# Separate completion semaphores for the convolution weight and the output bias loads in a four-chain GNN kernel, with a bias wait on GpSimd

A Trainium2 kernel in raw Bass, reviewed for correctness before it was run.

## The reference

~~~python
import numpy as np
import jax
import jax.numpy as jnp
def _softmax(x, axis=-1):
    return jax.nn.softmax(x, axis=axis)
def _gelu(x):
    return jax.nn.gelu(x, approximate=True)
def _silu(x):
    return jax.nn.silu(x)
def _sigmoid(x):
    return jax.nn.sigmoid(x)
def _layernorm(x, axis=-1, eps=1e-05):
    m = jnp.mean(x, axis=axis, keepdims=True)
    v = jnp.var(x, axis=axis, keepdims=True)
    return (x - m) / jnp.sqrt(v + eps)
def _scatter_add(tgt, idx, src, axis=0):
    return tgt.at[idx].add(src)
def _segment_sum(src, seg, n):
    return jax.ops.segment_sum(src, seg, n)
kernel_name = 'mk_adj_preln_d2_adj_r2_b6dfd7'
def setup_inputs(seed: int=0):
    np.random.seed(seed)
    _w = jnp.asarray
    def _rec_inputs():
        import jax
        import jax.numpy as jnp
        _gk = jax.random.key(seed)
        x = 7.22e-05 + 1 * jax.random.normal(jax.random.fold_in(_gk, 1), (32, 256, 128), jnp.float32)
        _a = jax.random.bernoulli(jax.random.fold_in(_gk, 2), 0.015625, (32, 256, 256))
        _af = _a.astype(jnp.float32)
        adj = _af
        _nm = jnp.ones((32, 256), dtype=bool)
        nodemask = jnp.where(_nm, 1.0, 0.0).astype(jnp.float32)
        return (x, adj, nodemask)
    x, adj, nodemask = _rec_inputs()
    def _L0_gnn_setup():
        import jax, jax.numpy as jnp
        import numpy as np
        B, N, D, C, L = (64, 256, 128, 128, 5)
        EDGE_P = 0.02
        def _gru_cell(m, h, w_ih, w_hh, b_ih, b_hh):
            gi = m @ w_ih.T + b_ih
            gh = h @ w_hh.T + b_hh
            i_r, i_z, i_n = jnp.split(gi, 3, axis=-1)
            h_r, h_z, h_n = jnp.split(gh, 3, axis=-1)
            r = jax.nn.sigmoid(i_r + h_r)
            z = jax.nn.sigmoid(i_z + h_z)
            n = jnp.tanh(i_n + r * h_n)
            return (1.0 - z) * n + z * h
        key = jax.random.key(seed)
        ks = jax.random.split(key, 8)
        x = jax.random.normal(ks[0], (B, N, D), dtype=jnp.float32)
        adj = (jax.random.uniform(ks[1], (B, N, N)) < EDGE_P).astype(jnp.float32)
        mask = jnp.ones((B, N), dtype=jnp.float32)
        s = 1.0 / np.sqrt(C).astype(np.float32)
        weight = jax.random.uniform(ks[2], (L, C, C), minval=-s, maxval=s, dtype=jnp.float32)
        w_ih = jax.random.uniform(ks[3], (3 * C, C), minval=-s, maxval=s, dtype=jnp.float32)
        w_hh = jax.random.uniform(ks[4], (3 * C, C), minval=-s, maxval=s, dtype=jnp.float32)
        b_ih = jax.random.uniform(ks[5], (3 * C,), minval=-s, maxval=s, dtype=jnp.float32)
        b_hh = jax.random.uniform(ks[6], (3 * C,), minval=-s, maxval=s, dtype=jnp.float32)
        return dict(x=x, adj=adj, mask=mask, weight=weight, w_ih=w_ih, w_hh=w_hh, b_ih=b_ih, b_hh=b_hh)
    _L0_gnn_all = _L0_gnn_setup()
    _L0_gnn_in = {k: v for k, v in _L0_gnn_all.items() if k in ('weight', 'w_ih', 'w_hh', 'b_ih', 'b_hh')}
    del _L0_gnn_all
    def _L1_gnn_setup():
        import jax, jax.numpy as jnp
        import numpy as np
        B, N, C_IN, C_OUT = (8, 1024, 128, 128)
        key = jax.random.key(seed)
        k1, k2, k3 = jax.random.split(key, 3)
        x = jax.random.normal(k1, (B, N, C_IN), dtype=jnp.float32)
        adj = jax.random.uniform(k2, (B, N, N), dtype=jnp.float32)
        limit = float(np.sqrt(6.0 / (C_IN + C_OUT)))
        weight = jax.random.uniform(k3, (C_IN, C_OUT), minval=-limit, maxval=limit, dtype=jnp.float32)
        bias = jnp.zeros((C_OUT,), dtype=jnp.float32)
        return {'x': x, 'adj': adj, 'weight': weight, 'bias': bias}
    _L1_gnn_all = _L1_gnn_setup()
    _L1_gnn_in = {k: v for k, v in _L1_gnn_all.items() if k in ('weight', 'bias')}
    del _L1_gnn_all
    return {'x': x, 'adj': adj, 'nodemask': nodemask, 'L0_gnn_weight': _L0_gnn_in['weight'], 'L0_gnn_w_ih': _L0_gnn_in['w_ih'], 'L0_gnn_w_hh': _L0_gnn_in['w_hh'], 'L0_gnn_b_ih': _L0_gnn_in['b_ih'], 'L0_gnn_b_hh': _L0_gnn_in['b_hh'], 'L1_gnn_weight': _L1_gnn_in['weight'], 'L1_gnn_bias': _L1_gnn_in['bias']}
def reference(x, adj, nodemask, L0_gnn_weight, L0_gnn_w_ih, L0_gnn_w_hh, L0_gnn_b_ih, L0_gnn_b_hh, L1_gnn_weight, L1_gnn_bias):
    import jax
    import jax.numpy as jnp
    def _L0_gnn_ref(x, adj, mask, weight, w_ih, w_hh, b_ih, b_hh):
        import jax, jax.numpy as jnp
        import numpy as np
        B, N, D, C, L = (64, 256, 128, 128, 5)
        EDGE_P = 0.02
        def _gru_cell(m, h, w_ih, w_hh, b_ih, b_hh):
            gi = m @ w_ih.T + b_ih
            gh = h @ w_hh.T + b_hh
            i_r, i_z, i_n = jnp.split(gi, 3, axis=-1)
            h_r, h_z, h_n = jnp.split(gh, 3, axis=-1)
            r = jax.nn.sigmoid(i_r + h_r)
            z = jax.nn.sigmoid(i_z + h_z)
            n = jnp.tanh(i_n + r * h_n)
            return (1.0 - z) * n + z * h
        A = (adj != 0).astype(x.dtype)
        h = x
        for l in range(weight.shape[0]):
            m = jnp.einsum('bnd,de->bne', h, weight[l])
            agg = jnp.einsum('bij,bid->bjd', A, m)
            h = _gru_cell(agg, h, w_ih, w_hh, b_ih, b_hh)
        return h * mask[..., None]
    def _L1_gnn_ref(x, adj, weight, bias):
        import jax, jax.numpy as jnp
        import numpy as np
        B, N, C_IN, C_OUT = (8, 1024, 128, 128)
        d_inv_sqrt = (jnp.sum(adj, axis=-1) + 1e-05) ** (-0.5)
        adj_norm = d_inv_sqrt[..., :, None] * adj * d_inv_sqrt[..., None, :]
        support = jnp.einsum('bni,io->bno', x, weight)
        return jnp.einsum('bnm,bmo->bno', adj_norm, support) + bias
    h = jnp.maximum(_layernorm(x, axis=-1), 0.0)
    x = x + _L0_gnn_ref(h, adj, nodemask, L0_gnn_weight, L0_gnn_w_ih, L0_gnn_w_hh, L0_gnn_b_ih, L0_gnn_b_hh)
    h = jnp.maximum(_layernorm(x, axis=-1), 0.0)
    x = x + _L1_gnn_ref(h, adj, L1_gnn_weight, L1_gnn_bias)
    return x
_drawn_inputs = setup_inputs
def setup_inputs(seed=0):
    import zlib
    import numpy as np
    out = dict(_drawn_inputs(seed))
    spreads = {'L1_gnn_bias': (0.0, 2.0)}
    factors = {}
    for name, (base, spread) in spreads.items():
        noise = np.random.default_rng([zlib.crc32(name.encode()), seed]).standard_normal(out[name].shape)
        drawn = base * np.exp(spread * noise) if base else spread * noise
        out[name] = jnp.asarray(drawn.astype(out[name].dtype))
    for name, factor in factors.items():
        out[name] = (out[name] * factor).astype(out[name].dtype)
    return out
~~~

## The kernel before

This version failed with a semaphore race:

~~~text
SemaphoreRace: Activation (I-3551) waits for semaphore $123 in_bias >= 16, which can be met by SP (I-61) (incremented it to 16) and also by SP (I-68) (incremented it to 80): on hardware the wait may pass after either.
~~~

Parts that the change does not touch are left out, as marked.

~~~python
import concourse.bass as bass
from concourse import mybir
from contextlib import ExitStack
def build(nc, x, adj, nodemask, w_msg, w_ih, w_hh, b_ih, b_hh, w_conv, b_conv, out):
    F32 = mybir.dt.float32
    F32R = mybir.dt.float32r
    ALU = mybir.AluOpType
    ACT = mybir.ActivationFunctionType
    AX = mybir.AxisListType
    B, N, D = x.shape
    L = w_msg.shape[0]
    P = 128
    K = N // P
    GB = 2
    T = GB * K
    COLS = T * P
    CH = 4
    ROUNDS = B // (GB * CH)
    STEPS = L * CH
    LAST = (L - 1) * CH
    ALL = STEPS * ROUNDS
    EPS = 1e-5
    NQ = 3
# ... lines 24 to 27 left out
    with ctx:
        def sb(name, shape, dt=F32):
            return ctx.enter_context(nc.sbuf_tensor(name, shape, dt))
        def per_chain(name, shape, dt=F32, n=CH):
            return [sb(f"{name}{i}", shape, dt) for i in range(n)]
        def bank(name):
            return ctx.enter_context(nc.psum_tensor(name, [P, COLS], F32))
        def sem(name):
            return ctx.enter_context(nc.semaphore(name))
        ident = sb("ident", [P, P])
        minus_half = sb("minus_half", [P, 2 * T])
        eps = sb("eps", [P, 2 * T])
        zero = sb("zero", [P, T])
        w_conv_f = sb("w_conv_f", [P, P])
        n_mask_rows = B * K
        small_rows = sb("small_rows", [n_mask_rows + 2 * NQ, P])
        small_cols = sb("small_cols", [P, n_mask_rows + 2 * NQ])
        mask_cols = small_cols[:, 0:n_mask_rows]
        b_ih_cols = small_cols[:, n_mask_rows:n_mask_rows + NQ]
        b_hh_cols = small_cols[:, n_mask_rows + NQ:n_mask_rows + 2 * NQ]
        b_rz = sb("b_rz", [P, 2])
        b_out = sb("b_out", [P, T, P])
        u_hi = sb("u_hi", [P, L, NQ * P], F32R)
        u_lo = sb("u_lo", [P, L, NQ * P], F32R)
        v_hi = sb("v_hi", [P, NQ * P], F32R)
        v_lo = sb("v_lo", [P, NQ * P], F32R)
        c_hi = sb("c_hi", [P, P], F32R)
        c_lo = sb("c_lo", [P, P], F32R)
        h = per_chain("h", [P, COLS])
        h_hi = per_chain("h_hi", [P, COLS], F32R)
        h_lo = per_chain("h_lo", [P, COLS], F32R)
        h_end_all = sb("h_end_all", [P, CH * COLS])
        h_end = [h_end_all[:, c * COLS:(c + 1) * COLS] for c in range(CH)]
        n_hi = per_chain("n_hi", [P, T, P], F32R)
        n_lo = per_chain("n_lo", [P, T, P], F32R)
        edge = per_chain("edge", [P, T, N], F32R)
        h0 = per_chain("h0", [P, T, P])
        adj_a = per_chain("adj_a", [P, T, N], n=2)
        adj_b = per_chain("adj_b", [P, T, N])
        x2 = per_chain("x2", [P, T, P])
        h2_all = sb("h2_all", [P, 2 * COLS])
        h2 = [h2_all[:, i * COLS:(i + 1) * COLS].rearrange("p (t d) -> p t d", t=T) for i in range(2)]
        h2_hi = per_chain("h2_hi", [P, T, P], F32R)
        h2_lo = per_chain("h2_lo", [P, T, P], F32R)
        at_hi = per_chain("at_hi", [P, GB, K, N], F32R)
        at_lo = per_chain("at_lo", [P, GB, K, N], F32R)
        g_hi, g_lo = ([a[c][:, 0, :, :].rearrange("p k n -> p (k n)") for c in range(CH)] for a in (at_hi, at_lo))
        W3 = NQ * P
        w_ih_rows = h_end_all[:, 0:W3].rearrange("p (q e) -> p q e", q=NQ)
        w_hh_rows = h_end_all[:, W3:2 * W3].rearrange("p (q e) -> p q e", q=NQ)
        w_ih_t = h_end_all[:, 2 * W3:3 * W3]
        w_msg_rows = h_end_all[:, 3 * W3:3 * W3 + L * P].rearrange("p (l e) -> p l e", l=L)
        w_msg_t = h2_all[:, 0:L * P]
        p_hi = per_chain("p_hi", [P, COLS], F32R, n=2)
        p_lo = per_chain("p_lo", [P, COLS], F32R, n=2)
        r_g = per_chain("r_g", [P, COLS], n=2)
        z_g = per_chain("z_g", [P, COLS], n=2)
        cand = per_chain("cand", [P, COLS], n=2)
        zh = per_chain("zh", [P, COLS], n=2)
        st1 = per_chain("st1", [P, T, 6])
        st2 = per_chain("st2", [P, T, 6])
        mv1 = per_chain("mv1", [P, 2, T])
        mv2 = per_chain("mv2", [P, 3, T])
        spare, spare_act = sb("spare", [P, 1]), sb("spare_act", [P, 1])
        inv1 = per_chain("inv1", [P, T])
        inv2 = per_chain("inv2", [P, 2 * T])
        inv2d = per_chain("inv2d", [P, T])
        shift1 = per_chain("shift1", [P, T])
        shift2 = per_chain("shift2", [P, T])
        ps_hn = [bank("ps_hn0"), bank("ps_hn1")]
        ps_r, ps_z, ps_in, ps_p, ps_t, ps_x = (bank(n) for n in ("ps_r", "ps_z", "ps_in", "ps_p", "ps_t", "ps_x"))
        in_x1 = [sem(f"in_x1_{c}") for c in range(CH)]
        in_a1 = [sem(f"in_a1_{c}") for c in range(CH)]
        in_x2 = [sem(f"in_x2_{c}") for c in range(CH)]
        in_a2 = [sem(f"in_a2_{c}") for c in range(CH)]
        stored = [sem(f"stored_{c}") for c in range(CH)]
        in_w, in_msg, in_small, in_bias = sem("in_w"), sem("in_msg"), sem("in_small"), sem("in_bias")
        t_ready, p_ready, r_ready, z_ready, gates_ready = (
            sem(n) for n in ("t_ready", "p_ready", "r_ready", "z_ready", "gates_ready"))
        hend_t, adj_t, g_ready, y_ready = (sem(n) for n in ("hend_t", "adj_t", "g_ready", "y_ready"))
        t_hi, p_split_hi, r_done, z_done, n_done = (
            sem(n) for n in ("t_hi", "p_split_hi", "r_done", "z_done", "n_done"))
        h_hi_done = sem("h_hi_done")
        n_hi_first = sem("n_hi_first")
        h0_done, ln2_done, adj_summed = sem("h0_done"), sem("ln2_done"), sem("adj_summed")
        h2_hi_done, at_hi_done, g_hi_done, y_done = (
            sem(n) for n in ("h2_hi_done", "at_hi_done", "g_hi_done", "y_done"))
        t_lo, p_split_lo, rhn_done, cand_done, zn_done, h_done = (
            sem(n) for n in ("t_lo", "p_split_lo", "rhn_done", "cand_done", "zn_done", "h_done"))
        st1_done, mv1_done, edge_done = (
            sem(n) for n in ("st1_done", "mv1_done", "edge_done"))
        x2_done, st2_done, mv2_done, at_lo_done, g_lo_done = (
            sem(n) for n in ("x2_done", "st2_done", "mv2_done", "at_lo_done", "g_lo_done"))
        zh_done = sem("zh_done")
        h_lo_done = sem("h_lo_done")
        h_first, n_lo_first, ve1_done, inv1_done, ve2_done, inv2_done, x3_done, h2_lo_done, out_done = (
            sem(n) for n in ("h_first", "n_lo_first", "ve1_done", "inv1_done", "ve2_done", "inv2_done",
                             "x3_done", "h2_lo_done", "out_done"))
        inv2d_done = sem("inv2d_done")
        mi1_done, shift1_done, mi2_done, shift2_done = (
            sem(n) for n in ("mi1_done", "shift1_done", "mi2_done", "shift2_done"))
        ident0, ident_done, const_done = sem("ident0"), sem("ident_done"), sem("const_done")
        wt_ready, wt_act, wt_dve, u_ready, u_hi_done, u_lo_done = (
            sem(n) for n in ("wt_ready", "wt_act", "wt_dve", "u_ready", "u_hi_done", "u_lo_done"))
        def slots(at, d):
            out = {}
            for c, k in enumerate(at):
                out.setdefault(k, []).append((c, d))
            return out
        def joined(*parts):
            out = {}
            for part in parts:
                for k, work in part.items():
                    out.setdefault(k, []).extend(work)
            return out
        CONV = {k: [(p[0], int(p[1]), int(p[2]), -1)] for k, p in enumerate(
            "h00 a00 h10 a01 h20 a10 h30 a11 a20 a21 a30 a31 g00 g10 y00 g20 y10 g30 y20 y30".split())}
        def products(text):
            out = {}
            for word in text.split():
                k, p = word.split(":")
                out.setdefault(int(k), []).append((p[0], int(p[1]), int(p[2]), 0 if p.endswith("'") else -1))
            return out
        CONV_LAST_MID = products("1:a00 2:a10 3:a11 4:a21 5:a30 9:g10 11:g20 13:g30 "
                                 "14:a00' 15:a01' 16:a11' 17:a21' 18:a31'")
        CONV_LAST = products("0:h00 1:a01 2:h10 3:a20 4:h20 5:a31 6:h30 7:g00 11:y00 12:y10 13:y20 14:y30 "
                             "15:a10' 16:a20' 17:a30' 18:h00' 19:h10'")
        CONV_END = products("0:h20 1:h30 2:g00 3:g10 4:y00 5:g20 6:y10 7:g30 8:y20 9:y30")
        STEADY = dict(
            conv=CONV, conv_mid={}, banks=[ps_x],
            sum_adj=slots([0, 1, 2, 4], -1), stats2=slots([2, 4, 6, 8], -1), norm2=slots([3, 5, 7, 9], -1),
            split2=slots([6, 8, 10, 12], -1), split2_lo=slots([6, 8, 10, 12], -1), bias=slots([5, 7, 9, 11], -1),
            stats1=slots([12, 14, 15, 17], 1), norm1=slots([13, 15, 16, 18], 1), edges=slots([16, 17, 18, 19], 1))
        START = dict(STEADY, stats1=slots([14, 16, 18, 19], 1), norm1=slots([17, 18, 19], 1),
                     edges=slots([17, 18], 1))
        FIRST = dict(STEADY, norm1=joined(STEADY["norm1"], {0: [(3, 0)]}),
                     edges=joined(STEADY["edges"], {0: [(2, 0)], 1: [(3, 0)]}))
        LAST_ROUND = dict(STEADY, conv=CONV_LAST, conv_mid=CONV_LAST_MID,
                          sum_adj=joined(STEADY["sum_adj"], slots([12, 13, 15, 16], 0)),
                          stats2=joined(STEADY["stats2"], {19: [(0, 0)]}))
        END = dict(STEADY, conv=CONV_END, banks=[ps_x, ps_r, ps_z, ps_in], sum_adj={},
                   stats2={0: [(1, -1)], 1: [(2, -1)], 2: [(3, -1)]}, norm2=slots([0, 1, 2, 3], -1),
                   split2=slots([0, 1, 2, 3], -1), split2_lo=slots([2, 3, 4, 5], -1), bias=slots([1, 2, 3, 4], -1))
        class Round:
            def __init__(self, eng, r, first=None, last=None):
                self.eng, self.r = eng, r
                self.least, self.most = (r, r) if first is None else (first, last)
                self.base, self.counts, self.seen = {}, {}, {}
                self.end = self.least == ROUNDS
                self.plan = {-1: START, 0: FIRST, ROUNDS - 1: LAST_ROUND, ROUNDS: END}.get(self.least, STEADY)
                self.products = [p for k in range(STEPS)
                                 for p in self.work("conv_mid", k) + self.work("conv", k)]
            def work(self, name, k):
                return [w for w in self.plan[name].get(k, []) if self.group(w[-1])]
            def bank(self, product):
                banks = self.plan["banks"]
                return banks[self.products.index(product) % len(banks)]
            def before(self, product):
                i = self.products.index(product) - len(self.plan["banks"])
                return self.products[i] if i >= 0 else None
            def step(self, k):
                return 0 <= self.least * STEPS + k and self.most * STEPS + k < ALL
            def group(self, d):
                return 0 <= self.least + d and self.most + d < ROUNDS
            def value(self, per_round, count):
                if isinstance(self.r, int):
                    return self.r * per_round + count
                assert self.least * per_round + count > 0, (per_round, count)
                if per_round not in self.base:
                    self.base[per_round] = self.eng.snap(self.r * per_round)
                key = per_round, count
                if key not in self.counts:
                    self.counts = {key: self.eng.snap(self.base[per_round] + count)}
                return self.counts[key]
            def wait(self, s, per_round, count):
                if self.most * per_round + count > 0 and count > self.seen.get(id(s), (s, count - 1))[1]:
                    self.seen[id(s)] = s, count
                    self.eng.wait_ge(s, self.value(per_round, count))
        UNITS = [15, 16, 17, 18, 18]
        def rounds(eng, body):
            body(Round(eng, -1))
            body(Round(eng, 0))
            with eng.Fori(1, ROUNDS - 1) as r:
                body(Round(eng, r, 1, ROUNDS - 2))
            body(Round(eng, ROUNDS - 1))
            body(Round(eng, ROUNDS))
        block = ctx.enter_context(nc.Block())
        @block.sync
        def _(sp):
            sp.dma_start(w_ih_rows, w_ih.rearrange("(q p) e -> p q e", p=P)).then_inc(in_w, 16)
            sp.dma_start(w_hh_rows, w_hh.rearrange("(q p) e -> p q e", p=P)).then_inc(in_w, 16)
            sp.dma_start(w_msg_rows, w_msg.rearrange("l d e -> d l e")).then_inc(in_msg, 16)
            def body(q):
                r = q.r
                if q.group(+1):
                    for c in range(CH):
                        q.wait(h_first, CH, c + 1)
                        sp.dma_start(h0[c][:], x_v[(r + 1) * CH + c]).then_inc(in_x1[c], 16)
                        if q.least == -1 and c == 0:
                            sp.dma_start(small_rows[0:n_mask_rows, :],
                                         nodemask.rearrange("b (k p) -> (b k) p", p=P)).then_inc(in_small, 16)
                            sp.dma_start(small_rows[n_mask_rows:n_mask_rows + NQ, :],
                                         b_ih.rearrange("(q p) -> q p", p=P)).then_inc(in_small, 16)
                            sp.dma_start(small_rows[n_mask_rows + NQ:n_mask_rows + 2 * NQ, :],
                                         b_hh.rearrange("(q p) -> q p", p=P)).then_inc(in_small, 16)
                        if q.least == -1 and c == 1:
                            sp.dma_start(w_conv_f[:], w_conv).then_inc(in_bias, 16)
                        if c < 2:
                            q.wait(edge_done, CH, CH + c - 1)
                            sp.dma_start(adj_a[c][:], adj_v[(r + 1) * CH + c]).then_inc(in_a1[c], 16)
                if q.least == -1:
                    for t in range(T):
                        sp.dma_start(b_out[:, t, :],
                                     b_conv.rearrange("(o d) -> o d", o=1).broadcast_to((P, P))).then_inc(in_bias, 16)
                if q.group(0):
                    for c in range(CH):
                        q.wait(at_lo_done, GB * CH, -GB * CH + GB * (c + 1))
                        sp.dma_start(adj_b[c][:], adj_v[r * CH + c]).then_inc(in_a2[c], 16)
                if q.group(+1):
                    for c in range(2, CH):
                        q.wait(edge_done, CH, CH + c - 1)
                        sp.dma_start(adj_a[c - 2][:], adj_v[(r + 1) * CH + c]).then_inc(in_a1[c], 16)
                for c in range(CH + 1):
                    if q.group(-1) and c < CH:
                        q.wait(out_done, CH, -CH + c + 1)
                        sp.dma_start(out_v[(r - 1) * CH + c], x2[c][:]).then_inc(stored[c], 16)
                    if q.group(0) and c > 0:
                        q.wait(stored[c - 1], 16, 0)
                        sp.dma_start(x2[c - 1][:], x_v[r * CH + c - 1]).then_inc(in_x2[c - 1], 16)
            rounds(sp, body)
            for c in range(CH):
                sp.wait_ge(stored[c], 16 * ROUNDS)
        @block.tensor
        def _(pe):
            pe.wait_ge(ident_done, 1)
            pe.wait_ge(in_w, 32)
            for i in range(NQ):
                nc.tensor.transpose(ps_r[:, i * P:(i + 1) * P], w_ih_rows[:, i, :], ident[:])
            for i in range(NQ):
                last = nc.tensor.transpose(ps_z[:, i * P:(i + 1) * P], w_hh_rows[:, i, :], ident[:])
            last.then_inc(wt_ready, 1)
            pe.wait_ge(in_msg, 16)
            for l in range(L):
                ps = ps_in if l < 4 else ps_p
                last = nc.tensor.transpose(ps[:, l % 4 * P:(l % 4 + 1) * P], w_msg_rows[:, l, :], ident[:])
            last.then_inc(wt_ready, 1)
            pe.wait_ge(wt_act, 2)
            pe.wait_ge(wt_dve, 1)
            for l in range(L):
                if l >= 2:
                    pe.wait_ge(u_lo_done, l - 1)
                nc.tensor.matmul(ps_hn[l % 2][:, 0:NQ * P], w_msg_t[:, l * P:(l + 1) * P], w_ih_t,
                                 start=True, stop=True).then_inc(u_ready, 1)
                if l == 1:
                    pe.wait_ge(in_small, 48)
                    n = n_mask_rows + 2 * NQ
                    nc.tensor.transpose(ps_t[:, 0:n], small_rows[:], ident[0:n, 0:n]).then_inc(wt_ready, 1)
            def mm3(o, w_hi, w_lo, m_hi, m_lo, start, stop):
                nc.tensor.matmul(o, w_hi, m_hi, start=start, stop=False)
                nc.tensor.matmul(o, w_hi, m_lo, start=False, stop=False)
                return nc.tensor.matmul(o, w_lo, m_hi, start=False, stop=stop)
            def gate_h(o, i, c, stop):
                w = slice(i * P, (i + 1) * P)
                return mm3(o[:], v_hi[:, w], v_lo[:, w], h_hi[c][:], h_lo[c][:], True, stop)
            def gate_m(o, i, l, k, start):
                w = slice(i * P, (i + 1) * P)
                return mm3(o[:], u_hi[:, l, w], u_lo[:, l, w], p_hi[k % 2][:], p_lo[k % 2][:], start, True)
            def hn_and_r(q, k):
                l, c = k // CH, k % CH
                if l:
                    q.wait(h_hi_done, LAST, k - CH + 1)
                    q.wait(h_lo_done, LAST, k - CH + 1)
                else:
# ... lines 301 to 375 left out
                                                   h_end[c][:, t * P:(t + 1) * P], ident[:])
                    last.then_inc(hend_t, 1)
                elif kind == "a":
                    q.wait(in_a2[c], 16, 16 * (d + 1))
                    for i in range(K):
                        for n in range(K):
                            last = nc.tensor.transpose(
                                ps[:, i * N + n * P:i * N + (n + 1) * P],
                                adj_b[c][:, b * K + n, i * P:(i + 1) * P], ident[:])
                    last.then_inc(adj_t, 1)
                elif kind == "g":
                    q.wait(h2_hi_done, CH, CH * d + c + 1)
                    q.wait(h2_lo_done, CH, CH * d + c + 1)
                    q.wait(at_hi_done, GB * CH, GB * (CH * d + c + 1))
                    q.wait(at_lo_done, GB * CH, GB * (CH * d + c + 1))
                    for b in range(GB):
                        for i in range(K):
                            last = mm3(ps[:, b * N:(b + 1) * N],
                                       h2_hi[c][:, b * K + i, :], h2_lo[c][:, b * K + i, :],
                                       at_hi[c][:, b, i, :], at_lo[c][:, b, i, :], i == 0, i == K - 1)
                    last.then_inc(g_ready, 1)
                else:
                    q.wait(g_hi_done, CH, CH * d + c + 1)
                    q.wait(g_lo_done, CH, CH * d + c + 1)
                    for t in range(T):
                        w = slice(t * P, (t + 1) * P)
                        last = mm3(ps[:, w], g_hi[c][:, w], g_lo[c][:, w], c_hi[:], c_lo[:], True, True)
                    last.then_inc(y_ready, 1)
            pe.wait_ge(wt_dve, 3)
            def body(q):
                if q.least == 0:
                    pe.wait_ge(u_hi_done, L)
                    pe.wait_ge(u_lo_done, L)
                for k in range(STEPS):
                    if q.step(k):
                        hn_and_r(q, k)
                    if q.step(k + 1):
                        aggregate(q, k + 1)
                    for product in q.work("conv_mid", k):
                        second_conv(q, product)
                    if q.step(k):
                        z_and_in(q, k)
                    for product in q.work("conv", k):
                        second_conv(q, product)
                    if q.step(k + 2):
                        transposes(q, k + 2)
                if q.least == 0:
                    pe.wait_ge(wt_act, 3)
                    pe.wait_ge(wt_dve, 5)
            rounds(pe, body)
        @block.scalar
        def _(act):
            act.wait_ge(const_done, 4)
            nc.scalar.activation(spare_act[:], spare_act[:], ACT.Sigmoid)
            act.wait_ge(wt_ready, 1)
            nc.scalar.activation(v_hi[:], ps_z[:, 0:NQ * P], ACT.Copy).then_inc(wt_act, 1)
            act.wait_ge(wt_ready, 2)
            nc.scalar.activation(w_msg_t[:, 0:COLS], ps_in[:], ACT.Copy)
            nc.scalar.activation(w_msg_t[:, COLS:L * P], ps_p[:, 0:L * P - COLS], ACT.Copy).then_inc(wt_act, 1)
            def weights(k):
                for l in range(L):
                    if UNITS[l] == k:
                        act.wait_ge(u_ready, l + 1)
                        nc.scalar.activation(u_hi[:, l, :], ps_hn[l % 2][:, 0:NQ * P],
                                             ACT.Copy).then_inc(u_hi_done, 1)
                if k == STEPS - 1:
                    act.wait_ge(in_bias, 16)
                    nc.scalar.activation(c_hi[:], w_conv_f[:], ACT.Copy).then_inc(wt_act, 1)
                    act.wait_ge(wt_dve, 4)
            def hi(dst, src):
                return nc.scalar.activation(dst, src, ACT.Copy)
            def leave(q, product):
                kind, c, b, d = product
                ps = q.bank(product)
                if kind == "a":
                    q.wait(adj_summed, CH, CH * d + c + 1)
                    q.wait(adj_t, GB * CH, GB * (CH * d + c) + b + 1)
                    hi(at_hi[c][:, b, :, :].rearrange("p k n -> p (k n)"), ps[:]).then_inc(at_hi_done, 1)
                elif kind == "g":
                    q.wait(g_ready, CH, CH * d + c + 1)
                    hi(g_hi[c], ps[:]).then_inc(g_hi_done, 1)
                elif kind == "y":
                    if not q.end:
                        q.wait(y_ready, CH, CH * d + c + 1)
                        q.wait(h2_lo_done, CH, CH * d + min(c + 3, CH))
                        if c >= 2:
                            q.wait(out_done, CH, CH * d + c - 1)
                        for t in range(T):
                            last = nc.scalar.activation(h2[c % 2][:, t, :], ps[:, t * P:(t + 1) * P], ACT.Copy,
                                                        scale=inv2[c][:, T + t:T + t + 1])
                        last.then_inc(y_done, 1)
            def sum_adj(q, c, d):
                q.wait(in_a2[c], 16, 16 * (d + 1))
                for t in range(T):
                    last = nc.scalar.activation(at_hi[c][:, t // K, t % K, :], adj_b[c][:, t, :],
                                                ACT.Copy, accum_out=mv2[c][:, 2, t:t + 1])
                last.then_inc(adj_summed, 1)
            def norm(dst, src, inv, shift):
                for t in range(T):
                    last = nc.scalar.activation(dst[:, t, :], src[:, t, :], ACT.Relu,
                                                bias=shift[:, t:t + 1], scale=inv[:, t:t + 1])
                return last
            def body(q):
                for k in range(STEPS):
                    c_next = (k + 1) % CH
                    if q.least < 0:
                        weights(k)
                    if q.step(k + 1):
                        q.wait(t_ready, STEPS, k + 2)
                        if (k + 1) % STEPS < CH:
                            q.wait(gates_ready, STEPS, k + 2 - CH)
                            hi(h_hi[c_next][:], ps_t[:]).then_inc(t_hi, 1)
                        else:
                            q.wait(p_ready, STEPS, k + 2 - CH)
                            hi(n_hi[c_next][:].rearrange("p t d -> p (t d)"), ps_t[:]).then_inc(t_hi, 1)
                    if q.step(k - 1):
                        q.wait(cand_done, STEPS, k)
                        nc.scalar.activation(cand[(k - 1) % 2][:], cand[(k - 1) % 2][:], ACT.Tanh,
                                             bias=b_ih_cols[:, 2:3]).then_inc(n_done, 1)
                    for product in q.work("conv", k - 1):
                        leave(q, product)
                    if q.step(k):
                        q.wait(r_ready, STEPS, k + 1)
                        q.wait(rhn_done, STEPS, k - 1)
                        nc.scalar.activation(r_g[k % 2][:], ps_r[:], ACT.Sigmoid,
                                             bias=b_rz[:, 0:1]).then_inc(r_done, 1)
                    if q.step(k + 1):
                        q.wait(p_ready, STEPS, k + 2)
                        q.wait(gates_ready, STEPS, k)
                        hi(p_hi[(k + 1) % 2][:], ps_p[:]).then_inc(p_split_hi, 1)
                    if q.step(k - 1) and (k - 1) % STEPS < LAST:
                        q.wait(h_done, STEPS, k)
                        q.wait(gates_ready, STEPS, k)
# ... lines 509 to 536 left out
                for product in q.work("conv", STEPS - 1):
                    leave(q, product)
            rounds(act, body)
        @block.vector
        def _(dve):
# ... lines 542 to 558 left out
            def last_weight():
                dve.wait_ge(wt_act, 3)
                nc.vector.tensor_tensor(c_lo[:], w_conv_f[:], c_hi[:].bitcast(F32), ALU.subtract).then_inc(wt_dve, 1)
            def lo(dst, src, part):
                return nc.vector.tensor_tensor(dst, src, part.bitcast(F32), ALU.subtract)
# ... lines 564 to 614 left out
            def body(q):
                for k in range(STEPS):
                    c_next, c_last = (k + 1) % CH, (k - 1) % CH
                    if q.least < 0:
                        weights(k)
                    if q.step(k + 1):
# ... lines 621 to 652 left out
                for product in q.work("conv", STEPS - 1):
                    leave(q, product)
                if q.least < 0:
                    last_weight()
            rounds(dve, body)
        @block.gpsimd
        def _(pool):
# ... lines 660 to 663 left out
            nc.gpsimd.memset(spare_act[:], 0.0).then_inc(const_done, 1)
            pool.wait_ge(ident0, 1)
            nc.gpsimd.affine_select(out=ident[:], in_=ident[:], compare_op=ALU.not_equal, fill=1.0, base=0,
                                    pattern=[[-1, P]], channel_multiplier=1).then_inc(ident_done, 1)
            pool.wait_ge(const_done, 4)
            def roots(q, mv, inv, n, added, rooted, count):
                nc.gpsimd.tensor_tensor(inv[:], mv[:, 1:n, :].rearrange("p s t -> p (s t)"),
                                        eps[:, 0:(n - 1) * T], ALU.add).then_inc(added, 1)
                q.wait(added, CH, count)
                nc.gpsimd.tensor_tensor(inv[:], inv[:], minus_half[:, 0:(n - 1) * T], ALU.pow).then_inc(rooted, 1)
                q.wait(rooted, CH, count)
            def shifts(q, shift, mv, scale, timed, done, count):
                nc.gpsimd.tensor_tensor(shift[:], mv[:, 0, :], scale, ALU.mult).then_inc(timed, 1)
                q.wait(timed, CH, count)
                nc.gpsimd.tensor_tensor(shift[:], zero[:], shift[:], ALU.subtract).then_inc(done, 1)
            def store_ready(q, product):
                kind, c, b, d = product
                if kind == "y" and not q.end:
                    q.wait(y_done, CH, CH * d + c + 1)
                    q.wait(x3_done, CH, CH * d + c + 1)
                    nc.gpsimd.tensor_tensor(x2[c][:], x2[c][:], h2[c % 2], ALU.add).then_inc(out_done, 1)
            def extras(q, k):
                for c, d in q.work("stats1", k):
                    q.wait(mv1_done, CH, CH * d + c + 1)
                    roots(q, mv1[c], inv1[c], 2, ve1_done, inv1_done, CH * d + c + 1)
                    shifts(q, shift1[c], mv1[c], inv1[c][:], mi1_done, shift1_done, CH * d + c + 1)
                for c, d in q.work("stats2", k):
                    q.wait(adj_summed, CH, CH * d + c + 1)
                    q.wait(mv2_done, CH, CH * d + c + 1)
                    roots(q, mv2[c], inv2[c], 3, ve2_done, inv2_done, CH * d + c + 1)
                    nc.gpsimd.tensor_tensor(inv2d[c][:], inv2[c][:, 0:T], inv2[c][:, T:2 * T],
                                            ALU.mult).then_inc(inv2d_done, 1)
                    q.wait(inv2d_done, CH, CH * d + c + 1)
                    shifts(q, shift2[c], mv2[c], inv2d[c][:], mi2_done, shift2_done, CH * d + c + 1)
                for c, d in q.work("bias", k):
                    q.wait(ln2_done, CH, CH * d + c + 1)
                    nc.gpsimd.tensor_tensor(x2[c][:], x2[c][:], b_out[:], ALU.add).then_inc(x3_done, 1)
            def body(q):
                busy = q.step(0)
                for k in range(STEPS):
                    c_next, c_last = (k + 1) % CH, (k - 1) % CH
                    if q.step(k + 1) and (k + 1) % STEPS < CH:
                        q.wait(t_lo, STEPS, k + 2)
                        nc.gpsimd.tensor_tensor(h[c_next][:], h_hi[c_next][:].bitcast(F32),
                                                h_lo[c_next][:].bitcast(F32), ALU.add).then_inc(h_first, 1)
                    if busy and k:
                        extras(q, k - 1)
                    for product in q.work("conv", k - 1):
                        store_ready(q, product)
                    if q.step(k - 1) and (k - 1) % STEPS < LAST:
                        q.wait(h_hi_done, LAST, k)
                        nc.gpsimd.tensor_tensor(h_lo[c_last][:], h[c_last][:], h_hi[c_last][:].bitcast(F32),
                                                ALU.subtract).then_inc(h_lo_done, 1)
                    if q.step(k + 2) and (k + 2) % STEPS < CH:
                        c = (k + 2) % CH
                        q.wait(n_hi_first, CH, (k + 2) // STEPS * CH + c + 1)
                        nc.gpsimd.tensor_tensor(n_lo[c][:], h0[c][:], n_hi[c][:].bitcast(F32),
                                                ALU.subtract).then_inc(n_lo_first, 1)
                    if not busy:
                        extras(q, k)
                    if q.step(k):
                        q.wait(z_done, STEPS, k + 1)
                        if k < CH:
                            q.wait(h_first, CH, k + 1)
                        nc.gpsimd.tensor_tensor(zh[k % 2][:], z_g[k % 2][:], h[k % CH][:],
                                                ALU.mult).then_inc(zh_done, 1)
                if busy:
                    extras(q, STEPS - 1)
                for product in q.work("conv", STEPS - 1):
                    store_ready(q, product)
            rounds(pool, body)
_INS = ["x", "adj", "nodemask", "L0_gnn_weight", "L0_gnn_w_ih", "L0_gnn_w_hh", "L0_gnn_b_ih", "L0_gnn_b_hh",
        "L1_gnn_weight", "L1_gnn_bias"]
def kernel(**inputs):
    import numpy as _np
    import concourse.bacc as _bacc
    from concourse import mybir as _mybir
    from concourse.bass_utils import run_bass_kernel_spmd as _run
    nc = _bacc.Bacc("TRN2", target_bir_lowering=False, num_devices=1)
    arrays, args = {}, []
    for name in _INS:
        a = _np.ascontiguousarray(inputs[name])
        arrays[f"in_{name}"] = a
        args.append(nc.dram_tensor(f"in_{name}", a.shape, _mybir.dt.from_np(a.dtype), kind="ExternalInput").ap())
    shape = inputs["x"].shape
    out = nc.dram_tensor("out", shape, _mybir.dt.from_np(_np.dtype("float32")), kind="ExternalOutput").ap()
    build(nc, *args, out)
    return _run(nc, [arrays], core_ids=[0]).results[0]["out"]
~~~

## The change

The kernel runs a five-layer gated graph network and a normalised graph convolution over 32 graphs, in four interleaved chains with hand-written semaphores. This version gives the load of `w_conv_f` its own semaphore, `in_conv`, so the Scalar engine can wait for that one transfer. `in_bias` now counts only the four transfers that fill `b_out`. GpSimd, which adds `b_out`, waits for all four at the end of round 0, before the first round that uses them.

~~~diff
--- before.py
+++ after.py
@@ -100,9 +100,10 @@
         in_a1 = [sem(f"in_a1_{c}") for c in range(CH)]
         in_x2 = [sem(f"in_x2_{c}") for c in range(CH)]
         in_a2 = [sem(f"in_a2_{c}") for c in range(CH)]
         stored = [sem(f"stored_{c}") for c in range(CH)]
-        in_w, in_msg, in_small, in_bias = sem("in_w"), sem("in_msg"), sem("in_small"), sem("in_bias")
+        in_w, in_msg, in_small, in_conv, in_bias = (
+            sem(n) for n in ("in_w", "in_msg", "in_small", "in_conv", "in_bias"))
         t_ready, p_ready, r_ready, z_ready, gates_ready = (
             sem(n) for n in ("t_ready", "p_ready", "r_ready", "z_ready", "gates_ready"))
         hend_t, adj_t, g_ready, y_ready = (sem(n) for n in ("hend_t", "adj_t", "g_ready", "y_ready"))
         t_hi, p_split_hi, r_done, z_done, n_done = (
@@ -230,9 +231,9 @@
                                          b_ih.rearrange("(q p) -> q p", p=P)).then_inc(in_small, 16)
                             sp.dma_start(small_rows[n_mask_rows + NQ:n_mask_rows + 2 * NQ, :],
                                          b_hh.rearrange("(q p) -> q p", p=P)).then_inc(in_small, 16)
                         if q.least == -1 and c == 1:
-                            sp.dma_start(w_conv_f[:], w_conv).then_inc(in_bias, 16)
+                            sp.dma_start(w_conv_f[:], w_conv).then_inc(in_conv, 16)
                         if c < 2:
                             q.wait(edge_done, CH, CH + c - 1)
                             sp.dma_start(adj_a[c][:], adj_v[(r + 1) * CH + c]).then_inc(in_a1[c], 16)
                 if q.least == -1:
@@ -438,9 +439,9 @@
                         act.wait_ge(u_ready, l + 1)
                         nc.scalar.activation(u_hi[:, l, :], ps_hn[l % 2][:, 0:NQ * P],
                                              ACT.Copy).then_inc(u_hi_done, 1)
                 if k == STEPS - 1:
-                    act.wait_ge(in_bias, 16)
+                    act.wait_ge(in_conv, 16)
                     nc.scalar.activation(c_hi[:], w_conv_f[:], ACT.Copy).then_inc(wt_act, 1)
                     act.wait_ge(wt_dve, 4)
             def hi(dst, src):
                 return nc.scalar.activation(dst, src, ACT.Copy)
@@ -728,8 +729,10 @@
                         nc.gpsimd.tensor_tensor(zh[k % 2][:], z_g[k % 2][:], h[k % CH][:],
                                                 ALU.mult).then_inc(zh_done, 1)
                 if busy:
                     extras(q, STEPS - 1)
+                if q.least == 0:
+                    pool.wait_ge(in_bias, 16 * T)
                 for product in q.work("conv", STEPS - 1):
                     store_ready(q, product)
             rounds(pool, body)
 _INS = ["x", "adj", "nodemask", "L0_gnn_weight", "L0_gnn_w_ih", "L0_gnn_w_hh", "L0_gnn_b_ih", "L0_gnn_b_hh",
~~~

## The check

The check is the build for the chip, then a run in the instruction-level simulator with its race detector on. The run must end, and the outputs must be finite and agree with the reference within bounds. The ways it can end:

A. it passes
B. a data race: two accesses to the same memory (SBUF, PSUM or DRAM) that nothing orders, a PSUM bank conflict among them
C. a semaphore race: a wait that different increments can meet, or an increment or clear that is not ordered with a wait and can change what the wait sees
D. deadlock or hang: instructions wait on each other for ever, whether the build finds the cycle, the simulator stops, or the run times out
E. NaN or inf turns up in an output or on the way
F. wrong values: finite, but they differ from the reference by more than the check allows
G. a read of memory that was never written or still holds another tile's data, or an access out of bounds
H. the build refuses the kernel: no space, an operand or instruction that the hardware rules do not allow, or a check of the builder such as low-precision accumulation
I. the chip stops the program with an error

## The review, before the run

Sizes: B=32, GB=2 and CH=4 give ROUNDS=4. T=4, STEPS=20. The bodies run for r=-1, 0, the loop over 1 and 2, then 3, then 4.

**`in_conv`.** There is one increment, `sp.dma_start(w_conv_f[:], w_conv).then_inc(in_conv, 16)`, under `q.least == -1 and c == 1`. There is one visible wait, `act.wait_ge(in_conv, 16)`, in `weights(STEPS - 1)`, which is called only when `q.least < 0`. Only that transfer can meet it, so the reported ambiguity is gone.

The other reader of `w_conv_f` is VectorE in `last_weight`. It waits `wt_act >= 3`, and the third `wt_act` increment is ScalarE's `c_hi` copy, issued after the `in_conv` wait. That is ordered transitively.

**`in_bias`.** Four DMAs of 16 each give 64, all issued in round -1. The wait is `16 * T` = 64, which needs every transfer complete. The DMA page of the Trainium skill says only the full increment means the data has landed, and the full total is what is asked for. The same shape, several unordered DMAs with a wait for their sum, already stands in `in_w` (2, wait 32) and `in_small` (3, wait 48). PE passed both before ScalarE could reach the wait that failed earlier, because `u_ready` 3 to 5 come after them.

**Readers of `b_out`.** The visible reader is GpSimd's `bias` work in `extras`. All its slots have d=-1, and `group(-1)` is false for r=-1 and r=0, so the first read is in round 1. The new wait is emitted only for `least == 0`, after round 0's last `extras` and before the loop, so program order covers rounds 1 to 4. `b_out` is never rewritten, and the four slices `b_out[:, t, :]` are disjoint.

**Hang through the new wait.** SP reaches the `b_out` loads in round -1 without blocking. The `h_first` values are -3 to 0 and the `edge_done` values are -1 and 0, and `Round.wait` emits nothing unless the value is positive. The later SP waits come after these loads.

**Stale threshold.** The old total was 80. A wait for 80 left in an omitted part would now hang. The visible GpSimd body has no other wait on `in_bias`, and ScalarE's only visible one was replaced. A leftover is possible but unlikely.

**Semaphore space.** `in_bias` was $123 as the 24th allocated, so numbering starts at $100. There are now 87, which ends near $186, under 256.

**`c_hi` and `c_lo`.** PE waits `wt_act` 3 and `wt_dve` 5 at the end of round 0. The first `y` product is in round 1.

**Buffers in flight.**
- `x2`: the store waits `out_done`, and the reload waits `stored[c]` at 16·r. GpSimd's two additions are ordered by `x3_done`.
- `adj_b`: the reload waits for the previous group's `at_lo_done`, which follows its transposes.
- `adj_a[c % 2]`: the `edge_done` counts 4r+3 to 4r+6 match the prior user of each slot.
- `at_hi` and `g_hi` alias: in the last round `sum_adj` at slots 12, 13, 15 and 16 trails the departures of `y00` to `y30` in iterations 12 to 15.
- `h2`: `y` waits `h2_lo_done` for chain c+2, and `out_done` for c >= 2.

**Shapes and numerics.** Nothing here changes. Nothing here changes the products: `mm3` uses three for its hi/lo splits. A zero row degree gives (1e-5)^-0.5, which is finite.

**Least trusted place.** The earlier failure came from ScalarE at k=19 of round -1. If the detector reports as the simulation proceeds, rounds 0 to 4 have not been shown clean. The riskiest part is the hand-over into `LAST_ROUND` and `END`. There `out_done` apparently moves from GpSimd to VectorE, and the second-convolution products use four PSUM banks instead of `ps_x` alone. Part of that code is omitted. The visible order, with GpSimd's `x3_done` following its last `out_done`, is sound if VectorE waits on `x3_done`.

Chances: A 70%, B 9%, C 7%, D 5%, E 1%, F 5%, G 1%, H 1%, I 1%.

Forecast: A

## The result

The version passed the check.

## Why

The earlier error and this pass together pin the repair. In the earlier version five transfers counted on `in_bias`: one for `w_conv_f` and four for `b_out`. ScalarE waited for only 16 of the total of 80. The error says that wait "may pass after either" of two SP instructions, so it did not single out the weight load.

**The weight load.** Now `sp.dma_start(w_conv_f[:], w_conv).then_inc(in_conv, 16)` is the only increment of `in_conv`. It is issued once, in round -1, and `act.wait_ge(in_conv, 16)` needs all of it. VectorE also reads `w_conv_f`, in `last_weight`. It first waits `wt_act >= 3`, and the third increment comes from ScalarE's `c_hi` copy, which stands after the `in_conv` wait. Had ScalarE kept its wait on `in_bias`, that semaphore would have counted only `b_out` loads, and nothing shown would have ordered the weight load before its readers.

**The bias load.** Four transfers of 16 give 64, and `pool.wait_ge(in_bias, 16 * T)` with T = 4 asks for 64. No proper subset of the four reaches it, so their landing order does not matter. A wait for 16 there would not have asked for all four. A wait left at 80 could never have been met, and GpSimd would have stopped at the end of round 0.

**Where that wait stands.** The visible reader of `b_out` is GpSimd's `bias` work, with d = -1. `group(-1)` is false for r = -1 and r = 0, so the first read is in round 1. The wait is emitted for `q.least == 0`, after round 0's last `extras` and before the `Fori`. GpSimd's own program order then covers every later read. One round later it would have come after the first read, and a wait placed only in the `END` body would have come after the reads of rounds 1 to 3.

**No cycle through the new wait.** Up to the `b_out` loads, SP's waits in round -1 have values -3 to 0 for `h_first` and -1 and 0 for `edge_done`. `Round.wait` emits nothing for a value that is not positive. SP therefore issues the loads without depending on GpSimd.

**The rest of the kernel.** The pass covers what the earlier stop left unproved: the later rounds, the hand-over to `LAST_ROUND` and `END`, the four-bank rotation, and the values. It also rules out a wait above 64 on `in_bias` in the omitted lines.

**Not settled.** The earlier version shows no GpSimd wait on `in_bias` at all. Whether its reads of `b_out` would have been reported as a data race, once the ScalarE wait was repaired, is not run. So the need for the added GpSimd wait is not settled. That the omitted lines order the `END` stores is known only by the pass.

## On a chip

The pass leaves open whether the hand-placed waits hold under real DMA and engine timing, and whether the F32R hi/lo products keep the same accuracy; no chip run is shown. The DMA page of the Trainium skill supports the two waits in the change, since it says that the data is known to have landed only when the full increment has arrived. For the rest, nothing shown goes beyond the simulator.

## The review in hindsight

The forecast was right. Two steps decided it: matching each total with its wait (16 on `in_conv`, 64 on `in_bias`), and placing GpSimd's wait before the first read by working out that `group(-1)` is false until round 1. The check that SP's early waits have non-positive values closed the hang.

The review put its remaining doubt on the later rounds, because the earlier run might have stopped at its first error. That was a fair reading of the evidence, and the pass removes the doubt.

One real gap remains. The review shows that the GpSimd wait precedes the first read and cannot hang, but does not say that the earlier version shows no GpSimd wait on `in_bias` between the `b_out` loads and GpSimd's addition. In the printed lines of that version the only wait on `in_bias` is ScalarE's wait for 16. Renaming the semaphore alone would have left `in_bias` without any visible wait.

## What to carry to other kernels

When several DMAs that may be in flight together count on one semaphore, a wait for less than their total does not name any one of them; give a transfer that is awaited alone its own semaphore, as the earlier error and this pass show. When a transfer is moved to another semaphore, recompute the totals of both and every wait on them. Then list each buffer that those transfers fill and find the line that now orders each of its readers.
